# A change to a kernel

A Trainium2 kernel in Tile for eight cores. Each change is traced through the code before it is run; then its result is given, and at the end why.

## The inputs

From the reference program:

~~~python
kernel_name = 'mk_recurrent_d1_jaxref_r4_265dea'
~~~

The reference program's inputs, by name, type and shape, before any split over the cores:

~~~text
L0_attn_x: bfloat16 [8, 512, 256]
L0_attn_W_qkv: bfloat16 [256, 768]
L0_attn_b_qkv: bfloat16 [768]
L0_attn_W_proj: bfloat16 [256, 256]
L0_attn_b_proj: bfloat16 [256]
L0_ffn_gate_w: bfloat16 [7, 256]
L0_ffn_expert_bias: bfloat16 [7]
L0_ffn_sw1: bfloat16 [256, 256]
L0_ffn_sb1: bfloat16 [256]
L0_ffn_sw2: bfloat16 [256, 256]
L0_ffn_sb2: bfloat16 [256]
L0_ffn_rw1: bfloat16 [7, 256, 256]
L0_ffn_rb1: bfloat16 [7, 256]
L0_ffn_rw2: bfloat16 [7, 256, 256]
L0_ffn_rb2: bfloat16 [7, 256]
~~~

## The kernel

This version passes the check below.

~~~python
import concourse.bass as bass
import concourse.tile as tile
from concourse import mybir
from concourse.libnrt import (
    PhysicalAddress,
    get_dma_mask_from_physical,
    logical_to_physical_core_id,
)
from concourse.masks import make_identity
F32 = mybir.dt.float32
BF16 = mybir.dt.bfloat16
AF = mybir.ActivationFunctionType
ALU = mybir.AluOpType
AX = mybir.AxisListType
PSUM = bass.MemoryType.PSUM
DRAM = bass.MemoryType.DRAM
DIAGS = [0, 1, 2, 4, 8, 16, 32, 64, 128, 256]
ND = 10
NEG = -1.0e30
def input_shard_spec():
    return {"L0_attn_x": (("core_a", "core_b", "hbm"), None, None)}
def ap_of(base, pattern, offset=0):
    return bass.AP(tensor=base.tensor, offset=base.offset + offset, ap=pattern)
def kernel(tc: tile.TileContext, ins: dict, outs: list) -> None:
    nc = tc.nc
    V, A, P, T, S = nc.vector, nc.scalar, nc.gpsimd, nc.tensor, nc.sync
    x_d = ins["L0_attn_x"]
    wqkv_d, bqkv_d = ins["L0_attn_W_qkv"], ins["L0_attn_b_qkv"]
    wp_d, bp_d = ins["L0_attn_W_proj"], ins["L0_attn_b_proj"]
    gate_d, eb_d = ins["L0_ffn_gate_w"], ins["L0_ffn_expert_bias"]
    sw1_d, sb1_d = ins["L0_ffn_sw1"], ins["L0_ffn_sb1"]
    sw2_d, sb2_d = ins["L0_ffn_sw2"], ins["L0_ffn_sb2"]
    rw1_d, rb1_d = ins["L0_ffn_rw1"], ins["L0_ffn_rb1"]
    rw2_d, rb2_d = ins["L0_ffn_rw2"], ins["L0_ffn_rb2"]
    out_d = outs[0]
    with (
        tc.tile_pool(name="const", bufs=1) as cp,
        tc.tile_pool(name="work", bufs=1) as wp,
        tc.tile_pool(name="rot", bufs=2) as rp,
        tc.tile_pool(name="dram", bufs=1, space=DRAM) as dp,
        tc.tile_pool(name="psg", bufs=3, space=PSUM) as pg,
        tc.tile_pool(name="psh", bufs=3, space=PSUM) as ph,
        tc.tile_pool(name="pso", bufs=2, space=PSUM) as po,
    ):
        x = wp.tile([128, 4, 256], BF16, name="x")
        xv = x_d[0].rearrange("(b p) c -> p b c", p=128)
        S.dma_start(out=x[:, 0:2], in_=xv[:, 0:2])
        A.dma_start(out=x[:, 2:4], in_=xv[:, 2:4])
        rows = cp.tile([34, 128], BF16, name="rows")
        S.dma_start(out=rows[0:14], in_=gate_d.rearrange("e (k p) -> (e k) p", p=128))
        A.dma_start(
            out=rows[14:18], in_=bqkv_d[0:512].rearrange("(r p) -> r p", p=128)
        )
        wqkv = cp.tile([128, 2, 768], BF16, name="wqkv")
        wqkv_v = wqkv_d.rearrange("(k p) n -> p k n", p=128)
        S.dma_start(out=wqkv[:, 0], in_=wqkv_v[:, 0])
        A.dma_start(out=wqkv[:, 1], in_=wqkv_v[:, 1])
        S.dma_start(out=rows[18:32], in_=rb1_d.rearrange("e (k p) -> (e k) p", p=128))
        A.dma_start(out=rows[32:34], in_=sb1_d[:].rearrange("(k p) -> k p", p=128))
        ebias = cp.tile([128, 7], BF16, name="ebias")
        A.dma_start(out=ebias[:], in_=eb_d[:].partition_broadcast(128))
        b2 = cp.tile([8, 256], BF16, name="b2")
        A.dma_start(out=b2[0:7], in_=rb2_d[:, :])
        A.dma_start(out=b2[7:8], in_=sb2_d[:].rearrange("(o c) -> o c", o=1))
        bp = cp.tile([1, 256], BF16, name="bp")
        A.dma_start(out=bp[:], in_=bp_d[:].rearrange("(o c) -> o c", o=1))
        w1 = cp.tile([128, 16, 256], BF16, name="w1")
        w2 = cp.tile([128, 16, 256], BF16, name="w2")
        S.dma_start(out=w1[:, 14:16], in_=sw1_d.rearrange("(k p) h -> p k h", p=128))
        rw1v = rw1_d.rearrange("e (k p) h -> p (e k) h", p=128)
        rw2v = rw2_d.rearrange("e (k p) h -> p (e k) h", p=128)
        S.dma_start(out=w1[:, 0:6], in_=rw1v[:, 0:6])
        S.dma_start(out=w1[:, 6:14], in_=rw1v[:, 6:14])
        wpr = cp.tile([128, 2, 256], BF16, name="wpr")
        wpv = wp_d.rearrange("(h a d) c -> a d h c", a=2, d=8)
        for a in range(2):
            for d in range(8):
                (S if d % 2 else A).dma_start(
                    out=wpr[d * 16 : (d + 1) * 16, a], in_=wpv[a, d]
                )
        bv = cp.tile([128, 2], BF16, name="bv")
        bvv = bqkv_d[512:768].rearrange("(h a d) -> a d h", a=2, d=8)
        with nc.allow_non_contiguous_dma("256 bias elements"):
            for a in range(2):
                for d in range(8):
                    P.dma_start(
                        out=bv[d * 16 : (d + 1) * 16, a : a + 1],
                        in_=bvv[a, d].rearrange("(h o) -> h o", o=1),
                    )
        S.dma_start(out=w2[:, 14:16], in_=sw2_d.rearrange("(k p) h -> p k h", p=128))
        S.dma_start(out=w2[:, 0:14], in_=rw2v)
        ident = cp.tile([128, 128], BF16, name="ident")
        make_identity(nc, ident[:])
        eps = cp.tile([128, 1], F32, name="eps")
        V.memset(eps[:], 1e-5)
        ones = cp.tile([128, 128], BF16, name="ones")
        P.memset(ones[:], 1.0)
        maskn = cp.tile([128, 2, ND, 16], BF16, name="maskn")
        P.memset(maskn[:], 0.0)
        for i, d in enumerate(DIAGS):
            if d == 0:
                continue
            if d >= 128:
                P.memset(maskn[:, 0 : (2 if d == 256 else 1), i], NEG)
            else:
                P.affine_select(
                    out=maskn[:, 0, i],
                    in_=maskn[:, 0, i],
                    pattern=[[0, 16]],
                    compare_op=ALU.is_ge,
                    fill=NEG,
                    base=-d,
                    channel_multiplier=1,
                )
        hsel = cp.tile([128, 8], BF16, name="hsel")
        P.memset(hsel[:], 1.0)
        P.affine_select(
            out=hsel[:], in_=hsel[:], pattern=[[-16, 8]], compare_op=ALU.is_ge,
            fill=0.0, base=0, channel_multiplier=1,
        )
        P.affine_select(
            out=hsel[:], in_=hsel[:], pattern=[[16, 8]], compare_op=ALU.is_ge,
            fill=0.0, base=15, channel_multiplier=-1,
        )
        kT = wp.tile([128, 2, 768], BF16, name="kT")
        P.memset(kT[:, :, 0:256], 0.0)
        vs = wp.tile([128, 8, 4, 256], BF16, name="vs")
        P.memset(vs[0:64, 1:8, 0, :], 0.0)
        stats = wp.tile([128, 4, 6], F32, name="stats")
        mv = wp.tile([128, 4, 2], F32, name="mv")
        rstd = wp.tile([128, 4], F32, name="rstd")
        xn = wp.tile([128, 4, 256], BF16, name="xn")
        for b in range(4):
            V.bn_stats(out=stats[:, b], in_=x[:, b])
        for b in range(4):
            V.bn_aggr(out=mv[:, b], in_=stats[:, b])
        A.activation(out=rstd[:], in_=mv[:, :, 1], func=AF.Sqrt, bias=eps[:])
        V.reciprocal(out=rstd[:], in_=rstd[:])
        for b in range(4):
            V.tensor_scalar(
                out=xn[:, b],
                in0=x[:, b],
                scalar1=mv[:, b, 0:1],
                scalar2=rstd[:, b : b + 1],
                op0=ALU.subtract,
                op1=ALU.mult,
            )
        xT = wp.tile([128, 2, 512], BF16, name="xT")
        xnT = wp.tile([128, 2, 512], BF16, name="xnT")
        cols = cp.tile([128, 34], F32, name="cols")
        gT = cp.tile([128, 7, 2], BF16, name="gT")
        xT_ps = pg.tile([128, 2, 512], BF16, name="xT_ps", tag="g")
        for b in range(4):
            for k in range(2):
                T.transpose(
                    xT_ps[:, k, b * 128 : (b + 1) * 128],
                    x[:, b, k * 128 : (k + 1) * 128],
                    ident[:],
                )
        A.copy(out=xT[:], in_=xT_ps[:])
        xnT_ps = pg.tile([128, 2, 512], BF16, name="xnT_ps", tag="g")
        for b in range(4):
            for k in range(2):
                T.transpose(
                    xnT_ps[:, k, b * 128 : (b + 1) * 128],
                    xn[:, b, k * 128 : (k + 1) * 128],
                    ident[:],
                )
        V.tensor_copy(out=xnT[:], in_=xnT_ps[:])
        cols_ps = pg.tile([128, 34], BF16, name="cols_ps", tag="g")
        T.transpose(cols_ps[:], rows[:], ident[0:34, 0:34])
        V.tensor_copy(out=cols[:], in_=cols_ps[:])
        V.tensor_copy(out=gT[:].rearrange("p e k -> p (e k)"), in_=cols_ps[:, 0:14])
        qT = wp.tile([128, 2, 512], BF16, name="qT")
        for which in range(2):
            for a in range(2):
                ps = pg.tile([128, 512], F32, name="qk_ps", tag="g")
                for k in range(2):
                    c0 = which * 256 + a * 128
                    T.matmul(
                        ps[:],
                        lhsT=wqkv[:, k, c0 : c0 + 128],
                        rhs=xnT[:, k],
                        start=k == 0,
                        stop=k == 1,
                    )
                dst = qT[:, a, :] if which == 0 else kT[:, a, 256:768]
                bc = cols[:, 14 + which * 2 + a : 15 + which * 2 + a]
                if a == 0:
                    A.activation(out=dst, in_=ps[:], func=AF.Identity, bias=bc)
                else:
                    V.tensor_scalar(
                        out=dst, in0=ps[:], scalar1=bc, scalar2=None, op0=ALU.add
                    )
        for h in range(2):
            ps = pg.tile([128, 2, 256], F32, name="v_ps", tag="g")
            for j in range(2):
                b = h * 2 + j
                for k in range(2):
                    T.matmul(
                        ps[:, j],
                        lhsT=xnT[:, k, b * 128 : (b + 1) * 128],
                        rhs=wqkv[:, k, 512:768],
                        start=k == 0,
                        stop=k == 1,
                    )
            for j in range(2):
                A.copy(
                    out=vs[:, 0, h * 2 + j].rearrange("p (d h) -> p d h", h=16),
                    in_=ps[:, j].rearrange("p (h d) -> p d h", d=16),
                )
        for i in range(1, 8):
            d = DIAGS[i]
            n = (128 - d) // 16 * 16
            pieces = [(d, d + n)] + ([(d + n, 128)] if d + n < 128 else [])
            for lo, hi in pieces:
                S.dma_start(out=vs[lo:hi, i], in_=vs[lo - d : hi - d, 0])
            S.dma_start(out=vs[0:d, i, 1:4], in_=vs[128 - d : 128, 0, 0:3])
        lg_ps = pg.tile([128, 5, 7], F32, name="lg_ps", tag="g")
        for b in range(4):
            for k in range(2):
                T.matmul(
                    lg_ps[:, b],
                    lhsT=xT[:, k, b * 128 : (b + 1) * 128],
                    rhs=gT[:, :, k],
                    start=k == 0,
                    stop=k == 1,
                )
        for k in range(2):
            T.matmul(lg_ps[:, 4], lhsT=ones[:], rhs=gT[:, :, k], start=k == 0, stop=k == 1)
        L = wp.tile([128, 4, 8], F32, name="L")
        comb = wp.tile([128, 4, 8], BF16, name="comb")
        P.memset(L[:], NEG)
        P.memset(comb[:], 1.0)
        r1 = wp.tile([128, 4, 8], F32, name="r1")
        r2 = wp.tile([128, 4, 8], F32, name="r2")
        gsum = wp.tile([128, 7], F32, name="gsum")
        m8 = wp.tile([128, 4, 8], F32, name="m8")
        den = wp.tile([128, 4], F32, name="den")
        bc47 = lambda ap: ap.unsqueeze(2).to_broadcast([128, 4, 7])
        V.tensor_copy(out=gsum[:], in_=lg_ps[:, 4])
        V.tensor_tensor(
            out=r1[:, :, 0:7],
            in0=gsum[:].unsqueeze(1).to_broadcast([128, 4, 7]),
            in1=bc47(mv[:, :, 0]),
            op=ALU.mult,
        )
        V.tensor_tensor(out=r1[:, :, 0:7], in0=lg_ps[:, 0:4], in1=r1[:, :, 0:7], op=ALU.subtract)
        V.tensor_tensor(out=r1[:, :, 0:7], in0=r1[:, :, 0:7], in1=bc47(rstd[:]), op=ALU.mult)
        V.tensor_tensor(
            out=L[:, :, 0:7],
            in0=r1[:, :, 0:7],
            in1=ebias[:].unsqueeze(1).to_broadcast([128, 4, 7]),
            op=ALU.add,
        )
        for b in range(4):
            V.max(out=m8[:, b], in_=L[:, b])
        V.tensor_tensor(
            out=r1[:, :, 0:7], in0=L[:, :, 0:7], in1=bc47(m8[:, :, 0]), op=ALU.subtract
        )
        V.tensor_tensor(
            out=r2[:, :, 0:7], in0=L[:, :, 0:7], in1=bc47(m8[:, :, 1]), op=ALU.is_ge
        )
        A.activation(out=r1[:, :, 0:7], in_=r1[:, :, 0:7], func=AF.Exp)
        V.tensor_tensor(out=r1[:, :, 0:7], in0=r1[:, :, 0:7], in1=r2[:, :, 0:7], op=ALU.mult)
        V.tensor_reduce(out=den[:], in_=r1[:, :, 0:7], axis=AX.X, op=ALU.add)
        V.reciprocal(out=den[:], in_=den[:])
        V.tensor_tensor(out=comb[:, :, 0:7], in0=r1[:, :, 0:7], in1=bc47(den[:]), op=ALU.mult)
        cT_ps = pg.tile([8, 512], BF16, name="cT_ps", tag="g")
        for b in range(4):
            T.transpose(cT_ps[:, b * 128 : (b + 1) * 128], comb[:, b], ident[:])
        combT = wp.tile([8, 512], BF16, name="combT")
        V.tensor_copy(out=combT[:], in_=cT_ps[:])
        comb_dr = dp.tile([7, 512], BF16, name="comb_dr")
        bc = wp.tile([128, 7, 512], BF16, name="bc")
        S.dma_start(out=comb_dr[:], in_=combT[0:7])
        S.dma_start(
            out=bc[:].rearrange("p e t -> p (e t)"),
            in_=comb_dr[:].rearrange("e t -> (e t)").partition_broadcast(128),
        )
        wn = wp.tile([128, 4, ND, 16], BF16, name="wn")
        for g in range(2):
            sc = pg.tile([128, 2, ND, 16], F32, name="sc", tag="g")
            if g == 0:
                T.matmul(
                    sc[:].rearrange("p b d h -> p (b d h)"),
                    lhsT=ident[:],
                    rhs=maskn[:].rearrange("p b d h -> p (b d h)"),
                    start=True,
                    stop=False,
                    skip_group_check=True,
                )
            for i, d in enumerate(DIAGS):
                lo = max(g * 256, d // 128 * 128)
                hi = (g + 1) * 256
                if lo >= hi:
                    continue
                pr = rp.tile([128, 2, 256], BF16, name="pr", tag="pr", bufs=4)
                V.tensor_tensor(
                    out=pr[:, :, 0 : hi - lo],
                    in0=qT[:, :, lo:hi],
                    in1=kT[:, :, 256 + lo - d : 256 + hi - d],
                    op=ALU.mult,
                )
                for b in range(lo // 128, hi // 128):
                    for a in range(2):
                        T.matmul(
                            sc[:, b - g * 2, i, a * 8 : (a + 1) * 8],
                            lhsT=pr[:, a, b * 128 - lo : (b + 1) * 128 - lo],
                            rhs=hsel[:],
                            start=g > 0,
                            stop=True,
                            skip_group_check=True,
                        )
            mx = rp.tile([128, 2, 16], F32, name="mx", tag="mx")
            V.tensor_reduce(
                out=mx[:], in_=sc[:].rearrange("p b d h -> p b h d"), axis=AX.X, op=ALU.max
            )
            sx = rp.tile([128, 2, ND, 16], F32, name="sx", tag="sx")
            V.tensor_tensor(
                out=sx[:],
                in0=sc[:],
                in1=mx[:].unsqueeze(2).to_broadcast([128, 2, ND, 16]),
                op=ALU.subtract,
            )
            A.activation(out=sx[:], in_=sx[:], func=AF.Exp, scale=0.25)
            sm = rp.tile([128, 2, 16], F32, name="sm", tag="sm")
            V.tensor_reduce(
                out=sm[:], in_=sx[:].rearrange("p b d h -> p b h d"), axis=AX.X, op=ALU.add
            )
            V.reciprocal(out=sm[:], in_=sm[:])
            V.tensor_tensor(
                out=wn[:, g * 2 : g * 2 + 2],
                in0=sx[:],
                in1=sm[:].unsqueeze(2).to_broadcast([128, 2, ND, 16]),
                op=ALU.mult,
            )
        avT = wp.tile([128, 2, 512], BF16, name="avT")
        for b in range(4):
            prod = rp.tile([128, ND, 256], BF16, name="prod", tag="prod")
            wb = lambda i0, i1: (
                wn[:, b, i0:i1].unsqueeze(2).to_broadcast([128, i1 - i0, 16, 16])
            )
            v4 = lambda ap: ap.rearrange("p i (d h) -> p i d h", h=16)
            for i0, i1 in ((0, 4), (4, 8)):
                V.tensor_tensor(
                    out=v4(prod[:, i0:i1]), in0=v4(vs[:, i0:i1, b]), in1=wb(i0, i1), op=ALU.mult
                )
            nd = 8
            for i, back in ((8, 1), (9, 2)):
                if b >= back:
                    nd = i + 1
                    V.tensor_tensor(
                        out=v4(prod[:, i : i + 1]),
                        in0=v4(vs[:, 0:1, b - back]),
                        in1=wb(i, i + 1),
                        op=ALU.mult,
                    )
            ps = pg.tile([128, 2, 128], F32, name="av_ps", tag="g")
            for a in range(2):
                for i in range(nd):
                    T.matmul(
                        ps[:, a],
                        lhsT=prod[:, i, a * 128 : (a + 1) * 128],
                        rhs=ident[:],
                        start=i == 0,
                        stop=i == nd - 1,
                    )
            A.copy(out=avT[:, :, b * 128 : (b + 1) * 128], in_=ps[:])
        pb_ps = pg.tile([1, 256], F32, name="pb_ps", tag="g")
        for a in range(2):
            T.matmul(pb_ps[:], lhsT=bv[:, a : a + 1], rhs=wpr[:, a], start=a == 0, stop=False)
        T.matmul(pb_ps[:], lhsT=ones[0:1, 0:1], rhs=bp[:], start=False, stop=True)
        pbias = cp.tile([1, 256], BF16, name="pbias")
        V.tensor_copy(out=pbias[:], in_=pb_ps[:])
        hT = wp.tile([128, 8, 2, 512], BF16, name="hT")
        for e in (7, 0, 1, 2, 3, 4, 5, 6):
            bcol = 32 if e == 7 else 18 + 2 * e
            for j in range(2):
                ps = ph.tile([128, 512], F32, name="h_ps", tag="h")
                for k in range(2):
                    T.matmul(
                        ps[:],
                        lhsT=w1[:, 2 * e + k, j * 128 : (j + 1) * 128],
                        rhs=xnT[:, k],
                        start=k == 0,
                        stop=k == 1,
                    )
                A.activation(
                    out=hT[:, e, j], in_=ps[:], func=AF.Gelu, bias=cols[:, bcol + j : bcol + j + 1]
                )
            if e < 7:
                (P if e < 5 else V).tensor_tensor(
                    out=hT[:, e],
                    in0=hT[:, e],
                    in1=bc[:, e].unsqueeze(1).to_broadcast([128, 2, 512]),
                    op=ALU.mult,
                )
        o = wp.tile([128, 4, 256], BF16, name="o")
        every = wp.tile([128, 4, 8, 256], BF16, name="every")
        for b in range(4):
            tsl = slice(b * 128, (b + 1) * 128)
            f_ps = po.tile([128, 256], F32, name="f_ps", tag="f")
            T.matmul(f_ps[:], lhsT=combT[:, tsl], rhs=b2[:], start=True, stop=False)
            for e in (7, 0, 1, 2, 3, 4, 5, 6):
                for j in range(2):
                    T.matmul(
                        f_ps[:],
                        lhsT=hT[:, e, j, tsl],
                        rhs=w2[:, 2 * e + j],
                        start=False,
                        stop=e == 6 and j == 1,
                    )
            s_ps = pg.tile([128, 256], F32, name="s_ps", tag="g")
            for a in range(2):
                T.matmul(s_ps[:], lhsT=avT[:, a, tsl], rhs=wpr[:, a], start=a == 0, stop=False)
            T.matmul(s_ps[:], lhsT=ones[0:1, :], rhs=pbias[:], start=False, stop=True)
            gl = rp.tile([128, 256], F32, name="gl", tag="gl")
            A.activation(out=gl[:], in_=f_ps[:], func=AF.Silu)
            V.tensor_tensor(out=gl[:], in0=s_ps[:], in1=gl[:], op=ALU.mult)
            V.tensor_tensor(out=o[:, b], in0=gl[:], in1=x[:, b], op=ALU.add)
        out_v = out_d.rearrange("r (b p) c -> b p r c", p=128)
        with tc.collective(
            replica_groups=[list(range(8))], shared_outs=[every[:]], sems=4
        ) as cc:
            for arm in tc.SwitchCoreId([mybir.EngineType.Pool, mybir.EngineType.SP], n=128):
                rank = arm.logical % 8
                lead = logical_to_physical_core_id(
                    arm.logical - rank, arm.node_id_4, trn_type="TRN2"
                )
                pa = PhysicalAddress.from_phys(lead)
                if rank == 0:
                    cc.wait_entry_barrier(synchronizes=[every[:]])
                for b in range(4):
                    if rank:
                        cc.remote_dma(
                            every[:, b, rank],
                            o[:, b],
                            remote_sem=cc.sems[b],
                            pid=pa.pnc,
                            routing_id=pa.rid,
                            dma_engine_mask=get_dma_mask_from_physical(arm.pa.phys, lead),
                        )
                    else:
                        total = 0
                        for r in range(1, 8):
                            src = logical_to_physical_core_id(
                                arm.logical + r, arm.node_id_4, trn_type="TRN2"
                            )
                            total += get_dma_mask_from_physical(src, lead).bit_count()
                        S.dma_start(out=out_v[b, :, 0], in_=o[:, b])
                        cc.wait_inc(cc.sems[b], total, acquire=[every[:, b]])
                        S.dma_start(out=out_v[b, :, 1:8], in_=every[:, b, 1:8])
~~~

## The check

Each version is built for the chip and then run in the instruction-level simulator with its race detector on. The run must end, and the outputs must be finite and agree with the reference within bounds. A version can fail by a data race, a semaphore race, a deadlock, NaN or inf, wrong values, a read of memory that it has not written, or a refusal by the build. The simulator fills memory that was never written with NaN and refuses most reads of bytes that still belong to an earlier tile. Tile gives a tile its slot at its first write; tiles of one tag take their slots in the order in which the code first writes them, while other ready work may be reordered; a deadlock over slots is found when the kernel is built.

## Change 1, to the kernel above

~~~diff
--- before.py
+++ after.py
@@ -19,8 +19,6 @@
 NEG = -1.0e30
 def input_shard_spec():
     return {"L0_attn_x": (("core_a", "core_b", "hbm"), None, None)}
-def ap_of(base, pattern, offset=0):
-    return bass.AP(tensor=base.tensor, offset=base.offset + offset, ap=pattern)
 def kernel(tc: tile.TileContext, ins: dict, outs: list) -> None:
     nc = tc.nc
     V, A, P, T, S = nc.vector, nc.scalar, nc.gpsimd, nc.tensor, nc.sync
@@ -39,62 +37,75 @@
         tc.tile_pool(name="rot", bufs=2) as rp,
         tc.tile_pool(name="dram", bufs=1, space=DRAM) as dp,
         tc.tile_pool(name="psg", bufs=3, space=PSUM) as pg,
-        tc.tile_pool(name="psh", bufs=3, space=PSUM) as ph,
-        tc.tile_pool(name="pso", bufs=2, space=PSUM) as po,
+        tc.tile_pool(name="psh", bufs=2, space=PSUM) as ph,
+        tc.tile_pool(name="pso", bufs=3, space=PSUM) as po,
+        tc.manual_schedule(engines={mybir.EngineType.Activation}),
     ):
         x = wp.tile([128, 4, 256], BF16, name="x")
         xv = x_d[0].rearrange("(b p) c -> p b c", p=128)
+        rows = cp.tile([36, 128], BF16, name="rows")
+        wqkv = cp.tile([128, 2, 768], BF16, name="wqkv")
+        wqkv_v = wqkv_d.rearrange("(k p) n -> p k n", p=128)
+        w1 = cp.tile([128, 16, 256], BF16, name="w1")
+        w2 = cp.tile([128, 16, 256], BF16, name="w2")
+        wpn = cp.tile([128, 2, 256], BF16, name="wpn")
+        rw1v = rw1_d.rearrange("e (k p) h -> p (e k) h", p=128)
+        rw2v = rw2_d.rearrange("e (k p) h -> p (e k) h", p=128)
         S.dma_start(out=x[:, 0:2], in_=xv[:, 0:2])
         A.dma_start(out=x[:, 2:4], in_=xv[:, 2:4])
-        rows = cp.tile([34, 128], BF16, name="rows")
-        S.dma_start(out=rows[0:14], in_=gate_d.rearrange("e (k p) -> (e k) p", p=128))
-        A.dma_start(
-            out=rows[14:18], in_=bqkv_d[0:512].rearrange("(r p) -> r p", p=128)
-        )
-        wqkv = cp.tile([128, 2, 768], BF16, name="wqkv")
-        wqkv_v = wqkv_d.rearrange("(k p) n -> p k n", p=128)
         S.dma_start(out=wqkv[:, 0], in_=wqkv_v[:, 0])
         A.dma_start(out=wqkv[:, 1], in_=wqkv_v[:, 1])
-        S.dma_start(out=rows[18:32], in_=rb1_d.rearrange("e (k p) -> (e k) p", p=128))
-        A.dma_start(out=rows[32:34], in_=sb1_d[:].rearrange("(k p) -> k p", p=128))
-        ebias = cp.tile([128, 7], BF16, name="ebias")
-        A.dma_start(out=ebias[:], in_=eb_d[:].partition_broadcast(128))
-        b2 = cp.tile([8, 256], BF16, name="b2")
-        A.dma_start(out=b2[0:7], in_=rb2_d[:, :])
-        A.dma_start(out=b2[7:8], in_=sb2_d[:].rearrange("(o c) -> o c", o=1))
-        bp = cp.tile([1, 256], BF16, name="bp")
-        A.dma_start(out=bp[:], in_=bp_d[:].rearrange("(o c) -> o c", o=1))
-        w1 = cp.tile([128, 16, 256], BF16, name="w1")
-        w2 = cp.tile([128, 16, 256], BF16, name="w2")
+        S.dma_start(out=rows[0:14], in_=gate_d.rearrange("e (k p) -> (e k) p", p=128))
+        A.dma_start(out=rows[14:20], in_=bqkv_d[:].rearrange("(r p) -> r p", p=128))
         S.dma_start(out=w1[:, 14:16], in_=sw1_d.rearrange("(k p) h -> p k h", p=128))
-        rw1v = rw1_d.rearrange("e (k p) h -> p (e k) h", p=128)
-        rw2v = rw2_d.rearrange("e (k p) h -> p (e k) h", p=128)
         S.dma_start(out=w1[:, 0:6], in_=rw1v[:, 0:6])
+        S.dma_start(out=wpn[:], in_=wp_d.rearrange("(k p) c -> p k c", p=128))
         S.dma_start(out=w1[:, 6:14], in_=rw1v[:, 6:14])
-        wpr = cp.tile([128, 2, 256], BF16, name="wpr")
-        wpv = wp_d.rearrange("(h a d) c -> a d h c", a=2, d=8)
-        for a in range(2):
-            for d in range(8):
-                (S if d % 2 else A).dma_start(
-                    out=wpr[d * 16 : (d + 1) * 16, a], in_=wpv[a, d]
-                )
-        bv = cp.tile([128, 2], BF16, name="bv")
-        bvv = bqkv_d[512:768].rearrange("(h a d) -> a d h", a=2, d=8)
-        with nc.allow_non_contiguous_dma("256 bias elements"):
-            for a in range(2):
-                for d in range(8):
-                    P.dma_start(
-                        out=bv[d * 16 : (d + 1) * 16, a : a + 1],
-                        in_=bvv[a, d].rearrange("(h o) -> h o", o=1),
-                    )
         S.dma_start(out=w2[:, 14:16], in_=sw2_d.rearrange("(k p) h -> p k h", p=128))
         S.dma_start(out=w2[:, 0:14], in_=rw2v)
-        ident = cp.tile([128, 128], BF16, name="ident")
-        make_identity(nc, ident[:])
+        wide = cp.tile([128, 3, 128], BF16, name="wide")
+        ident = wide[:, 1]
+        V.memset(wide[:], 0.0)
+        P.affine_select(
+            out=ident,
+            in_=ident,
+            pattern=[[-1, 128]],
+            compare_op=ALU.not_equal,
+            fill=1.0,
+            base=0,
+            channel_multiplier=1,
+        )
+        P.dma_start(out=rows[20:34], in_=rb1_d.rearrange("e (k p) -> (e k) p", p=128))
+        P.dma_start(out=rows[34:36], in_=sb1_d[:].rearrange("(k p) -> k p", p=128))
+        ebias = cp.tile([128, 7], BF16, name="ebias")
+        P.dma_start(out=ebias[:], in_=eb_d[:].partition_broadcast(128))
         eps = cp.tile([128, 1], F32, name="eps")
         V.memset(eps[:], 1e-5)
+        warm = cp.tile([128, 512], BF16, name="warm")
+        V.memset(warm[:], 0.0)
         ones = cp.tile([128, 128], BF16, name="ones")
-        P.memset(ones[:], 1.0)
+        V.memset(ones[:], 1.0)
+        kT = wp.tile([128, 2, 768], BF16, name="kT")
+        V.memset(kT[:, :, 0:256], 0.0)
+        vs = wp.tile([128, 8, 4, 256], BF16, name="vs")
+        V.memset(vs[0:64, 1:8, 0, :], 0.0)
+        L = wp.tile([128, 4, 8], F32, name="L")
+        comb = wp.tile([128, 4, 8], BF16, name="comb")
+        V.memset(L[:], NEG)
+        V.memset(comb[:], 1.0)
+        warm_ps = ph.tile([128, 512], F32, name="warm_ps", tag="h")
+        for _ in range(9):
+            T.matmul(warm_ps[:], lhsT=warm[:, 0:128], rhs=warm[:], start=True, stop=True)
+        hsel = cp.tile([128, 8], BF16, name="hsel")
+        P.memset(hsel[:], 1.0)
+        P.affine_select(
+            out=hsel[:], in_=hsel[:], pattern=[[-16, 8]], compare_op=ALU.is_ge,
+            fill=0.0, base=0, channel_multiplier=1,
+        )
+        P.affine_select(
+            out=hsel[:], in_=hsel[:], pattern=[[16, 8]], compare_op=ALU.is_ge,
+            fill=0.0, base=15, channel_multiplier=-1,
+        )
         maskn = cp.tile([128, 2, ND, 16], BF16, name="maskn")
         P.memset(maskn[:], 0.0)
         for i, d in enumerate(DIAGS):
@@ -112,68 +123,65 @@
                     base=-d,
                     channel_multiplier=1,
                 )
-        hsel = cp.tile([128, 8], BF16, name="hsel")
-        P.memset(hsel[:], 1.0)
-        P.affine_select(
-            out=hsel[:], in_=hsel[:], pattern=[[-16, 8]], compare_op=ALU.is_ge,
-            fill=0.0, base=0, channel_multiplier=1,
-        )
-        P.affine_select(
-            out=hsel[:], in_=hsel[:], pattern=[[16, 8]], compare_op=ALU.is_ge,
-            fill=0.0, base=15, channel_multiplier=-1,
-        )
-        kT = wp.tile([128, 2, 768], BF16, name="kT")
-        P.memset(kT[:, :, 0:256], 0.0)
-        vs = wp.tile([128, 8, 4, 256], BF16, name="vs")
-        P.memset(vs[0:64, 1:8, 0, :], 0.0)
+        b2 = cp.tile([8, 256], BF16, name="b2")
+        P.dma_start(out=b2[0:7], in_=rb2_d[:, :])
+        P.dma_start(out=b2[7:8], in_=sb2_d[:].rearrange("(o c) -> o c", o=1))
+        bp = cp.tile([1, 256], BF16, name="bp")
+        P.dma_start(out=bp[:], in_=bp_d[:].rearrange("(o c) -> o c", o=1))
         stats = wp.tile([128, 4, 6], F32, name="stats")
         mv = wp.tile([128, 4, 2], F32, name="mv")
         rstd = wp.tile([128, 4], F32, name="rstd")
         xn = wp.tile([128, 4, 256], BF16, name="xn")
-        for b in range(4):
-            V.bn_stats(out=stats[:, b], in_=x[:, b])
-        for b in range(4):
-            V.bn_aggr(out=mv[:, b], in_=stats[:, b])
-        A.activation(out=rstd[:], in_=mv[:, :, 1], func=AF.Sqrt, bias=eps[:])
-        V.reciprocal(out=rstd[:], in_=rstd[:])
-        for b in range(4):
-            V.tensor_scalar(
-                out=xn[:, b],
-                in0=x[:, b],
-                scalar1=mv[:, b, 0:1],
-                scalar2=rstd[:, b : b + 1],
-                op0=ALU.subtract,
-                op1=ALU.mult,
-            )
         xT = wp.tile([128, 2, 512], BF16, name="xT")
         xnT = wp.tile([128, 2, 512], BF16, name="xnT")
-        cols = cp.tile([128, 34], F32, name="cols")
-        gT = cp.tile([128, 7, 2], BF16, name="gT")
         xT_ps = pg.tile([128, 2, 512], BF16, name="xT_ps", tag="g")
         for b in range(4):
             for k in range(2):
                 T.transpose(
-                    xT_ps[:, k, b * 128 : (b + 1) * 128],
-                    x[:, b, k * 128 : (k + 1) * 128],
-                    ident[:],
-                )
-        A.copy(out=xT[:], in_=xT_ps[:])
-        xnT_ps = pg.tile([128, 2, 512], BF16, name="xnT_ps", tag="g")
-        for b in range(4):
-            for k in range(2):
-                T.transpose(
-                    xnT_ps[:, k, b * 128 : (b + 1) * 128],
-                    xn[:, b, k * 128 : (k + 1) * 128],
-                    ident[:],
-                )
-        V.tensor_copy(out=xnT[:], in_=xnT_ps[:])
-        cols_ps = pg.tile([128, 34], BF16, name="cols_ps", tag="g")
-        T.transpose(cols_ps[:], rows[:], ident[0:34, 0:34])
+                    xT_ps[:, k, b * 128 : (b + 1) * 128], x[:, b, k * 128 : (k + 1) * 128], ident
+                )
+        for g in range(2):
+            bs = (2 * g, 2 * g + 1)
+            gs = slice(2 * g, 2 * g + 2)
+            for b in bs:
+                V.bn_stats(out=stats[:, b], in_=x[:, b])
+            for b in bs:
+                V.bn_aggr(out=mv[:, b], in_=stats[:, b])
+            A.activation(out=rstd[:, gs], in_=mv[:, gs, 1], func=AF.Sqrt, bias=eps[:])
+            V.reciprocal(out=rstd[:, gs], in_=rstd[:, gs])
+            xnT_ps = pg.tile([128, 2, 256], BF16, name="xnT_ps", tag="g")
+            for b in bs:
+                V.tensor_scalar(
+                    out=xn[:, b],
+                    in0=x[:, b],
+                    scalar1=mv[:, b, 0:1],
+                    scalar2=rstd[:, b : b + 1],
+                    op0=ALU.subtract,
+                    op1=ALU.mult,
+                )
+                for k in range(2):
+                    T.transpose(
+                        xnT_ps[:, k, (b - 2 * g) * 128 : (b - 2 * g + 1) * 128],
+                        xn[:, b, k * 128 : (k + 1) * 128],
+                        ident,
+                    )
+            dst = xnT[:, :, g * 256 : (g + 1) * 256]
+            if g == 0:
+                V.tensor_copy(out=dst, in_=xnT_ps[:])
+                A.copy(out=xT[:], in_=xT_ps[:])
+            else:
+                A.copy(out=dst, in_=xnT_ps[:])
+        cols = cp.tile([128, 36], F32, name="cols")
+        gT = cp.tile([128, 7, 2], BF16, name="gT")
+        bv = cp.tile([128, 2], BF16, name="bv")
+        cols_ps = pg.tile([128, 36], BF16, name="cols_ps", tag="g")
+        T.transpose(cols_ps[:], rows[:], ident[0:36, 0:36])
         V.tensor_copy(out=cols[:], in_=cols_ps[:])
         V.tensor_copy(out=gT[:].rearrange("p e k -> p (e k)"), in_=cols_ps[:, 0:14])
+        V.tensor_copy(out=bv[:], in_=cols_ps[:, 18:20])
         qT = wp.tile([128, 2, 512], BF16, name="qT")
-        for which in range(2):
-            for a in range(2):
+        for a in range(2):
+            for which in range(2):
                 ps = pg.tile([128, 512], F32, name="qk_ps", tag="g")
                 for k in range(2):
                     c0 = which * 256 + a * 128
@@ -185,15 +193,15 @@
                         stop=k == 1,
                     )
                 dst = qT[:, a, :] if which == 0 else kT[:, a, 256:768]
-                bc = cols[:, 14 + which * 2 + a : 15 + which * 2 + a]
-                if a == 0:
-                    A.activation(out=dst, in_=ps[:], func=AF.Identity, bias=bc)
+                bcol = cols[:, 14 + which * 2 + a : 15 + which * 2 + a]
+                if which == 0:
+                    A.activation(out=dst, in_=ps[:], func=AF.Identity, bias=bcol)
                 else:
                     V.tensor_scalar(
-                        out=dst, in0=ps[:], scalar1=bc, scalar2=None, op0=ALU.add
+                        out=dst, in0=ps[:], scalar1=bcol, scalar2=None, op0=ALU.add
                     )
         for h in range(2):
-            ps = pg.tile([128, 2, 256], F32, name="v_ps", tag="g")
+            ps = ph.tile([128, 2, 256], F32, name="v_ps", tag="h")
             for j in range(2):
                 b = h * 2 + j
                 for k in range(2):
@@ -204,11 +212,10 @@
                         start=k == 0,
                         stop=k == 1,
                     )
-            for j in range(2):
-                A.copy(
-                    out=vs[:, 0, h * 2 + j].rearrange("p (d h) -> p d h", h=16),
-                    in_=ps[:, j].rearrange("p (h d) -> p d h", d=16),
-                )
+            A.copy(
+                out=vs[:, 0, h * 2 : h * 2 + 2].rearrange("p j (d h) -> p j d h", h=16),
+                in_=ps[:].rearrange("p j (h d) -> p j d h", d=16),
+            )
         for i in range(1, 8):
             d = DIAGS[i]
             n = (128 - d) // 16 * 16
@@ -216,7 +223,47 @@
             for lo, hi in pieces:
                 S.dma_start(out=vs[lo:hi, i], in_=vs[lo - d : hi - d, 0])
             S.dma_start(out=vs[0:d, i, 1:4], in_=vs[128 - d : 128, 0, 0:3])
-        lg_ps = pg.tile([128, 5, 7], F32, name="lg_ps", tag="g")
+        sc = []
+        for g in range(2):
+            sc_g = pg.tile([128, 2, ND, 16], F32, name="sc", tag="g")
+            sc.append(sc_g)
+            if g == 0:
+                T.matmul(
+                    sc_g[:].rearrange("p b d h -> p (b d h)"),
+                    lhsT=ident,
+                    rhs=maskn[:].rearrange("p b d h -> p (b d h)"),
+                    start=True,
+                    stop=False,
+                    skip_group_check=True,
+                )
+            order = [0, 8, 9, 1, 2, 3, 4, 5, 6, 7]
+            for i in order:
+                d = DIAGS[i]
+                lo = max(g * 256, d // 128 * 128)
+                hi = (g + 1) * 256
+                if lo >= hi:
+                    continue
+                on_pool = i in ((0, 1) if g == 0 else (0, 9, 1))
+                pr = rp.tile(
+                    [128, 2, 256], BF16, name="pr", tag="prp" if on_pool else "pr", bufs=4
+                )
+                (P if on_pool else V).tensor_tensor(
+                    out=pr[:, :, 0 : hi - lo],
+                    in0=qT[:, :, lo:hi],
+                    in1=kT[:, :, 256 + lo - d : 256 + hi - d],
+                    op=ALU.mult,
+                )
+                for b in range(lo // 128, hi // 128):
+                    for a in range(2):
+                        T.matmul(
+                            sc_g[:, b - g * 2, i, a * 8 : (a + 1) * 8],
+                            lhsT=pr[:, a, b * 128 - lo : (b + 1) * 128 - lo],
+                            rhs=hsel[:],
+                            start=g > 0,
+                            stop=True,
+                            skip_group_check=True,
+                        )
+        lg_ps = ph.tile([128, 5, 7], F32, name="lg_ps", tag="h")
         for b in range(4):
             for k in range(2):
                 T.matmul(
@@ -228,49 +275,48 @@
                 )
         for k in range(2):
             T.matmul(lg_ps[:, 4], lhsT=ones[:], rhs=gT[:, :, k], start=k == 0, stop=k == 1)
-        L = wp.tile([128, 4, 8], F32, name="L")
-        comb = wp.tile([128, 4, 8], BF16, name="comb")
-        P.memset(L[:], NEG)
-        P.memset(comb[:], 1.0)
-        r1 = wp.tile([128, 4, 8], F32, name="r1")
-        r2 = wp.tile([128, 4, 8], F32, name="r2")
-        gsum = wp.tile([128, 7], F32, name="gsum")
+        lg = wp.tile([128, 5, 7], F32, name="lg")
+        r1 = wp.tile([128, 4, 7], F32, name="r1")
+        r2 = wp.tile([128, 4, 7], F32, name="r2")
         m8 = wp.tile([128, 4, 8], F32, name="m8")
-        den = wp.tile([128, 4], F32, name="den")
+        th = wp.tile([128, 4], F32, name="th")
+        wt = wp.tile([128, 4, 2], F32, name="wt")
         bc47 = lambda ap: ap.unsqueeze(2).to_broadcast([128, 4, 7])
-        V.tensor_copy(out=gsum[:], in_=lg_ps[:, 4])
-        V.tensor_tensor(
-            out=r1[:, :, 0:7],
-            in0=gsum[:].unsqueeze(1).to_broadcast([128, 4, 7]),
+        A.copy(out=lg[:], in_=lg_ps[:])
+        P.tensor_tensor(
+            out=r1[:],
+            in0=lg[:, 4].unsqueeze(1).to_broadcast([128, 4, 7]),
             in1=bc47(mv[:, :, 0]),
             op=ALU.mult,
         )
-        V.tensor_tensor(out=r1[:, :, 0:7], in0=lg_ps[:, 0:4], in1=r1[:, :, 0:7], op=ALU.subtract)
-        V.tensor_tensor(out=r1[:, :, 0:7], in0=r1[:, :, 0:7], in1=bc47(rstd[:]), op=ALU.mult)
-        V.tensor_tensor(
+        P.tensor_tensor(out=r1[:], in0=lg[:, 0:4], in1=r1[:], op=ALU.subtract)
+        P.tensor_tensor(out=r1[:], in0=r1[:], in1=bc47(rstd[:]), op=ALU.mult)
+        P.tensor_tensor(
             out=L[:, :, 0:7],
-            in0=r1[:, :, 0:7],
+            in0=r1[:],
             in1=ebias[:].unsqueeze(1).to_broadcast([128, 4, 7]),
             op=ALU.add,
         )
         for b in range(4):
             V.max(out=m8[:, b], in_=L[:, b])
-        V.tensor_tensor(
-            out=r1[:, :, 0:7], in0=L[:, :, 0:7], in1=bc47(m8[:, :, 0]), op=ALU.subtract
-        )
-        V.tensor_tensor(
-            out=r2[:, :, 0:7], in0=L[:, :, 0:7], in1=bc47(m8[:, :, 1]), op=ALU.is_ge
-        )
-        A.activation(out=r1[:, :, 0:7], in_=r1[:, :, 0:7], func=AF.Exp)
-        V.tensor_tensor(out=r1[:, :, 0:7], in0=r1[:, :, 0:7], in1=r2[:, :, 0:7], op=ALU.mult)
-        V.tensor_reduce(out=den[:], in_=r1[:, :, 0:7], axis=AX.X, op=ALU.add)
-        V.reciprocal(out=den[:], in_=den[:])
-        V.tensor_tensor(out=comb[:, :, 0:7], in0=r1[:, :, 0:7], in1=bc47(den[:]), op=ALU.mult)
-        cT_ps = pg.tile([8, 512], BF16, name="cT_ps", tag="g")
+        V.tensor_tensor(out=th[:], in0=m8[:, :, 0], in1=m8[:, :, 1], op=ALU.subtract)
+        A.activation(out=th[:], in_=th[:], func=AF.Tanh, scale=0.5)
+        V.tensor_scalar(
+            out=wt[:, :, 0], in0=th[:], scalar1=0.5, scalar2=0.5, op0=ALU.mult, op1=ALU.add
+        )
+        V.tensor_scalar(
+            out=wt[:, :, 1], in0=th[:], scalar1=-0.5, scalar2=0.5, op0=ALU.mult, op1=ALU.add
+        )
+        V.tensor_tensor(out=r1[:], in0=L[:, :, 0:7], in1=bc47(m8[:, :, 0]), op=ALU.is_ge)
+        V.tensor_tensor(out=r2[:], in0=L[:, :, 0:7], in1=bc47(m8[:, :, 1]), op=ALU.is_ge)
+        V.tensor_tensor(out=r1[:], in0=r1[:], in1=bc47(th[:]), op=ALU.mult)
+        V.tensor_tensor(out=r2[:], in0=r2[:], in1=bc47(wt[:, :, 1]), op=ALU.mult)
+        V.tensor_tensor(out=comb[:, :, 0:7], in0=r1[:], in1=r2[:], op=ALU.add)
+        cT_ps = ph.tile([8, 512], BF16, name="cT_ps", tag="h")
         for b in range(4):
-            T.transpose(cT_ps[:, b * 128 : (b + 1) * 128], comb[:, b], ident[:])
+            T.transpose(cT_ps[:, b * 128 : (b + 1) * 128], comb[:, b], ident)
         combT = wp.tile([8, 512], BF16, name="combT")
-        V.tensor_copy(out=combT[:], in_=cT_ps[:])
+        A.copy(out=combT[:], in_=cT_ps[:])
         comb_dr = dp.tile([7, 512], BF16, name="comb_dr")
         bc = wp.tile([128, 7, 512], BF16, name="bc")
         S.dma_start(out=comb_dr[:], in_=combT[0:7])
@@ -278,52 +324,50 @@
             out=bc[:].rearrange("p e t -> p (e t)"),
             in_=comb_dr[:].rearrange("e t -> (e t)").partition_broadcast(128),
         )
+        hT = wp.tile([128, 8, 2, 512], BF16, name="hT")
+        gated_on_dve = (5, 6)
+        def first_layer(e, j):
+            bcol = 34 if e == 7 else 20 + 2 * e
+            ps = ph.tile([128, 512], F32, name="h_ps", tag="h")
+            for k in range(2):
+                T.matmul(
+                    ps[:],
+                    lhsT=w1[:, 2 * e + k, j * 128 : (j + 1) * 128],
+                    rhs=xnT[:, k],
+                    start=k == 0,
+                    stop=k == 1,
+                )
+            A.activation(
+                out=hT[:, e, j], in_=ps[:], func=AF.Gelu, bias=cols[:, bcol + j : bcol + j + 1]
+            )
+            if e < 7 and j == 1:
+                (V if e in gated_on_dve else P).tensor_tensor(
+                    out=hT[:, e],
+                    in0=hT[:, e],
+                    in1=bc[:, e].unsqueeze(1).to_broadcast([128, 2, 512]),
+                    op=ALU.mult,
+                )
+        for e in (7, 0, 1):
+            for j in range(2):
+                first_layer(e, j)
         wn = wp.tile([128, 4, ND, 16], BF16, name="wn")
+        sxs = []
         for g in range(2):
-            sc = pg.tile([128, 2, ND, 16], F32, name="sc", tag="g")
-            if g == 0:
-                T.matmul(
-                    sc[:].rearrange("p b d h -> p (b d h)"),
-                    lhsT=ident[:],
-                    rhs=maskn[:].rearrange("p b d h -> p (b d h)"),
-                    start=True,
-                    stop=False,
-                    skip_group_check=True,
-                )
-            for i, d in enumerate(DIAGS):
-                lo = max(g * 256, d // 128 * 128)
-                hi = (g + 1) * 256
-                if lo >= hi:
-                    continue
-                pr = rp.tile([128, 2, 256], BF16, name="pr", tag="pr", bufs=4)
-                V.tensor_tensor(
-                    out=pr[:, :, 0 : hi - lo],
-                    in0=qT[:, :, lo:hi],
-                    in1=kT[:, :, 256 + lo - d : 256 + hi - d],
-                    op=ALU.mult,
-                )
-                for b in range(lo // 128, hi // 128):
-                    for a in range(2):
-                        T.matmul(
-                            sc[:, b - g * 2, i, a * 8 : (a + 1) * 8],
-                            lhsT=pr[:, a, b * 128 - lo : (b + 1) * 128 - lo],
-                            rhs=hsel[:],
-                            start=g > 0,
-                            stop=True,
-                            skip_group_check=True,
-                        )
             mx = rp.tile([128, 2, 16], F32, name="mx", tag="mx")
             V.tensor_reduce(
-                out=mx[:], in_=sc[:].rearrange("p b d h -> p b h d"), axis=AX.X, op=ALU.max
+                out=mx[:], in_=sc[g][:].rearrange("p b d h -> p b h d"), axis=AX.X, op=ALU.max
             )
             sx = rp.tile([128, 2, ND, 16], F32, name="sx", tag="sx")
             V.tensor_tensor(
                 out=sx[:],
-                in0=sc[:],
+                in0=sc[g][:],
                 in1=mx[:].unsqueeze(2).to_broadcast([128, 2, ND, 16]),
                 op=ALU.subtract,
             )
             A.activation(out=sx[:], in_=sx[:], func=AF.Exp, scale=0.25)
+            sxs.append(sx)
+        for g in range(2):
+            sx = sxs[g]
             sm = rp.tile([128, 2, 16], F32, name="sm", tag="sm")
             V.tensor_reduce(
                 out=sm[:], in_=sx[:].rearrange("p b d h -> p b h d"), axis=AX.X, op=ALU.add
@@ -335,8 +379,28 @@
                 in1=sm[:].unsqueeze(2).to_broadcast([128, 2, ND, 16]),
                 op=ALU.mult,
             )
+        wpr = cp.tile([128, 2, 256], BF16, name="wpr")
+        pbias = cp.tile([1, 256], BF16, name="pbias")
+        def projection_constants():
+            ps = pg.tile([128, 2, 256], F32, name="wpr_ps", tag="g")
+            for a in range(2):
+                for k in range(2):
+                    T.matmul(
+                        ps[:, a],
+                        lhsT=wide[:, 1 - k : 3 - k]
+                        .rearrange("p w (h d) -> p d (w h)", d=16)[:, a * 8 : (a + 1) * 8],
+                        rhs=wpn[:, k],
+                        start=k == 0,
+                        stop=k == 1,
+                    )
+            A.copy(out=wpr[:], in_=ps[:])
+            pb_ps = pg.tile([1, 256], F32, name="pb_ps", tag="g")
+            for k in range(2):
+                T.matmul(pb_ps[:], lhsT=bv[:, k : k + 1], rhs=wpn[:, k], start=k == 0, stop=False)
+            T.matmul(pb_ps[:], lhsT=ones[0:1, 0:1], rhs=bp[:], start=False, stop=True)
+            A.copy(out=pbias[:], in_=pb_ps[:])
         avT = wp.tile([128, 2, 512], BF16, name="avT")
-        for b in range(4):
+        def weighted_values(b):
             prod = rp.tile([128, ND, 256], BF16, name="prod", tag="prod")
             wb = lambda i0, i1: (
                 wn[:, b, i0:i1].unsqueeze(2).to_broadcast([128, i1 - i0, 16, 16])
@@ -362,40 +426,25 @@
                     T.matmul(
                         ps[:, a],
                         lhsT=prod[:, i, a * 128 : (a + 1) * 128],
-                        rhs=ident[:],
+                        rhs=ident,
                         start=i == 0,
                         stop=i == nd - 1,
                     )
             A.copy(out=avT[:, :, b * 128 : (b + 1) * 128], in_=ps[:])
-        pb_ps = pg.tile([1, 256], F32, name="pb_ps", tag="g")
-        for a in range(2):
-            T.matmul(pb_ps[:], lhsT=bv[:, a : a + 1], rhs=wpr[:, a], start=a == 0, stop=False)
-        T.matmul(pb_ps[:], lhsT=ones[0:1, 0:1], rhs=bp[:], start=False, stop=True)
-        pbias = cp.tile([1, 256], BF16, name="pbias")
-        V.tensor_copy(out=pbias[:], in_=pb_ps[:])
-        hT = wp.tile([128, 8, 2, 512], BF16, name="hT")
-        for e in (7, 0, 1, 2, 3, 4, 5, 6):
-            bcol = 32 if e == 7 else 18 + 2 * e
-            for j in range(2):
-                ps = ph.tile([128, 512], F32, name="h_ps", tag="h")
-                for k in range(2):
-                    T.matmul(
-                        ps[:],
-                        lhsT=w1[:, 2 * e + k, j * 128 : (j + 1) * 128],
-                        rhs=xnT[:, k],
-                        start=k == 0,
-                        stop=k == 1,
-                    )
-                A.activation(
-                    out=hT[:, e, j], in_=ps[:], func=AF.Gelu, bias=cols[:, bcol + j : bcol + j + 1]
-                )
-            if e < 7:
-                (P if e < 5 else V).tensor_tensor(
-                    out=hT[:, e],
-                    in0=hT[:, e],
-                    in1=bc[:, e].unsqueeze(1).to_broadcast([128, 2, 512]),
-                    op=ALU.mult,
-                )
+        rest = [(e, j) for e in (2, 3, 4, 5, 6) for j in range(2)]
+        for ej in rest[0:3]:
+            first_layer(*ej)
+        projection_constants()
+        weighted_values(0)
+        for ej in rest[3:5]:
+            first_layer(*ej)
+        weighted_values(1)
+        for ej in rest[5:7]:
+            first_layer(*ej)
+        weighted_values(2)
+        for ej in rest[7:10]:
+            first_layer(*ej)
+        weighted_values(3)
         o = wp.tile([128, 4, 256], BF16, name="o")
         every = wp.tile([128, 4, 8, 256], BF16, name="every")
         for b in range(4):
~~~

### Trace

1. Hunks in order.
 - `ap_of` is removed.
 - Pools become psg 3, psh 2, pso 3, and `tc.manual_schedule` is entered for Activation.
 - Loads move; `rows` grows to 36; `wpn` replaces the `wpr`/`bv` DMAs; `wide` holds `ident`; `warm` and `warm_ps` (tag h) are new; memsets move to V.
 - The norm splits into halves `g`, with `xnT_ps` [128,2,256].
 - `cols` becomes 36 wide and `bv` comes from `cols_ps`.
 - The q/k order and evacuating engines change; `v_ps` moves to tag h with one 3-free-dim copy.
 - Scores move up: list `sc`, tags `pr`/`prp`, some products on P.
 - Gating uses `lg`, tanh, `r1`, `r2`, `wt`; `cT_ps` goes to tag h.
 - `first_layer`, `projection_constants` and `weighted_values` become functions, interleaved.

2. PSUM space and `ap_of`. The pools need 3+2+3 = 8 banks, and each partition has 8. The largest tile, `[128, 512]` F32, is 2048 bytes, one bank. No printed line calls `ap_of`.

3. `rows` and its columns. Writers: 0:14 gate, 14:20 `bqkv_d` (768/128 = 6), 20:34 `rb1_d`, 34:36 `sb1_d`; 14+6+14+2 = 36, so the transpose reads only written rows. Readers: `14 + which * 2 + a` gives 14..17; `bcol` is 34 for e=7, 20 for e=0, 32 for e=6 with j=1 at 33. `bv` takes 18:20. The even bf16 count keeps the transpose's pairs aligned.

4. `ident`. `V.memset(wide[:], 0.0)` precedes the `P.affine_select` on block 1. The value p−j is zero only on the diagonal, where `not_equal` fails and 1.0 is filled. Blocks 0 and 2 stay written zeros. `ident[0:36, 0:36]` indexes a 128×128 view.

5. Does the selection matmul rebuild the old `wpr`? For k=0, `wide[:, 1:3]` is identity then zero. The view `p d (w h)` has w step 128 and h step 16, with 8 h per block; 8·16 = 128, so w and h merge into one step-16 dim of 16. Column m = d·16 + w·8 + h picks p = h·16 + a·8 + d at w=0. Thus k=0 fills heads 0–7. For k=1, `wide[:, 0:2]` has the identity at w=1, filling heads 8–15 from row 128 + h·16 + a·8 + d. The old load put row `(h a d)` at partition d·16+h, the same place. The operand takes its partitions from dim 0 and its 8×16 free elements give 128 stationary columns. Groups a=0 and a=1 share a bank but run one after the other, so a's `start` clears only bits of a finished sum; the Trainium skill's PSUM page says data stays.

6. `pbias`. `bv[p,k]` is bias 128k+p and `wpn[p,k]` is projection row 128k+p; the sum is over natural order and equals the old permuted sum. `bp` is loaded on P before.

7. Norm halves. For g=0: stats of b=0,1, Sqrt over `mv[:, 0:2, 1]`, reciprocal, then `xn` and transposes at columns 0 and 128. For g=1 the columns are again 0 and 128 of a fresh tile, copied to `xnT` 256:512. Both halves are written before q/k reads. Tag g holds `xT_ps`, `xnT_ps`0 and, after `A.copy(out=xT[:]...)`, a free slot follows; three slots cover it.

8. `v_ps` copy. Out is `p j d h` with steps 256, 16, 1; in is steps 256, 1, 16. Equal shapes, three free dims. `vs[0:64, 1:8, 0]` still gets zeros, and the shift DMAs fill the rest: for d=1, n=112, pieces (1,113) and (113,128), rows 0:1 for blocks 1:4.

9. Scores. In g=0 the mask matmul starts the bank, then products accumulate; i=9 has lo=256=hi and is skipped, i=8 has lo=128, so b=1 only. In g=1 each slice gets one `start=True` matmul. Slices never accumulate there, so cleared bits lose nothing. Products on P read `qT` and `kT` in SBUF, legal for GpSimd; `kT[:, :, 0:256]` is zeroed. Order of i changes no slice.

10. Gating. `lg` lands in SBUF, so P never sees PSUM. All five rows of `lg_ps` are written before `A.copy`. `L` column 7 keeps NEG. With t = tanh((m0−m1)/2), top-1 gets t + (0.5−0.5t) = 0.5+0.5t, which is sigmoid(m0−m1), and the second gets 0.5−0.5t. The others fail both `is_ge`. Is using `th` rather than `wt[:, :, 0]` on `r1` an error? No: `r2` includes the top entry, so the difference t is exactly what must be added. `wt[:, :, 0]` is simply unread. `comb` column 7 remains 1.0.

11. Can the fixed Activation order deadlock against slots? In code order the live counts are: g at most 2 (`xT_ps` with `xnT_ps`, the two `sc`); h: `warm_ps`, `v_ps`, `lg_ps`, `cT_ps`, `h_ps`, each consumed before the next is needed; `sx` 2 of 2; `prod` and `gl` 1. Each Activation operation depends only on earlier-written code: Exp depends on `sc` and `mx`, Tanh on `m8`, `pbias` on `bv`. Tags fill in code order, so no later tile can take a slot an earlier one needs. `warm_ps` is never read but its last access is its ninth matmul.

12. Names. `bc` inside `first_layer` is the [128,7,512] tile, since the column variable is now `bcol`; the call comes after `bc` is loaded. `xnT`, `cols` and `w1` are written earlier. `rest` has 10 entries, split 0:3, 3:5, 5:7, 7:10, so every e and j runs once; the first loop covers 7, 0, 1. Multiplying at j==1 sees both halves.

13. PSUM engine pairs. `sc` is read by V alone, `lg_ps`, `cT_ps`, `wpr_ps` and `pb_ps` by A alone, `cols_ps` by V alone; T writes before each. No two engines are left unordered on one tile's bank, and live tiles do not share banks.

14. Collective. Its lines are untouched, and `o` and `every` are written as before. The code defining `manual_schedule` is not printed.

15. Weighing. No fault follows from the steps. The riskiest new access is the stationary view of `wide`, closed by the stride merge 8·16 = 128 and the block slice `1 - k : 3 - k`. The remaining doubt is the builder's treatment of that view and of manual scheduling. The forecast is a pass.

Verdict before the run: it passes the check (chance of passing: 80 in 100).

### Result

The version was refused by the build.

~~~text
AssertionError: matmul: the stationary operand (lhsT) lowers to [[384, 128], [1, 8], [16, 16]], which must be a [K, M] pattern with exactly one free dimension (got 3 dims including the partition dim); slice or rearrange lhsT so its free dims merge (the compiler back end: "RHS AP can only have one free dimension")
~~~

## Trying a fix

The build refuses the `wpr_ps` matmul in `projection_constants`: its stationary operand lowers to `[[384, 128], [1, 8], [16, 16]]`. Here 384 is the row of `wide`, 128 the partitions, `[1, 8]` the eight values of d, and `[16, 16]` the merged (w h). Step 5 merged w with h, since 8·16 = 128, but stopped there. The eight d and sixteen (w h) cannot merge, because a merge needs the outer step to be 16·16 = 256 and it is 1. Counting 128 elements does not make one free dimension. Change 1 set this off with the rearranged `lhsT`. A repair must lay the permuted selection out contiguously before the matmul. Copying it once into SBUF keeps the natural load of `wpn`. The other printed `lhsT` operands each have one free step.

~~~diff
--- before.py
+++ after.py
@@ -383,4 +383,10 @@
         pbias = cp.tile([1, 256], BF16, name="pbias")
         def projection_constants():
+            sel = cp.tile([128, 2, 256], BF16, name="sel")
+            for k in range(2):
+                V.tensor_copy(
+                    out=sel[:, k].rearrange("p (d w) -> p d w", w=16),
+                    in_=wide[:, 1 - k : 3 - k].rearrange("p w (h d) -> p d (w h)", d=16),
+                )
             ps = pg.tile([128, 2, 256], F32, name="wpr_ps", tag="g")
             for a in range(2):
@@ -388,6 +394,5 @@
                     T.matmul(
                         ps[:, a],
-                        lhsT=wide[:, 1 - k : 3 - k]
-                        .rearrange("p w (h d) -> p d (w h)", d=16)[:, a * 8 : (a + 1) * 8],
+                        lhsT=sel[:, k, a * 128 : (a + 1) * 128],
                         rhs=wpn[:, k],
                         start=k == 0,
~~~

Each `lhsT` is now 128 adjacent elements of `sel`, so it has one free dimension. Column d·16 + w·8 + h holds the same selection as before, and `a * 128` equals the old start of eight d times sixteen. Both copy sides have shape 128, 16, 16. `sel` adds 1 KiB per partition and no PSUM. The remaining risk is a later fault that the refusal hid, chiefly in the manual Activation order around the collective; a pass is the likelier outcome. Chance of passing: 82 in 100.

The patched version passed the check.

The pass confirms that the build accepts the copy into `sel` and `sel[:, k, a * 128 : (a + 1) * 128]` as `lhsT`, and that the outputs agree with the reference; the patched version was not run on a chip. The patch cures the fault for the check. The try said that a repair must lay the selection out contiguously; that is stricter than the rule, which asks only that the free dimensions merge into one, and loading `wpr` by the sixteen DMAs as before would also avoid the refused operand. The patched matmul no longer reads `wide` directly, and the patch adds two Vector copies and 1 KiB per partition. The same copies could stand right after the `P.affine_select` that fills `ident`.

## Why change 1 failed

The rule comes from the message: without `perf_mode=DoubleRow`, as here, a matmul's `lhsT` must be `[K, M]` with exactly one free dimension, so all its free dimensions must merge into a single step. Before the change no `lhsT` was a rearranged view. Sixteen DMAs put the projection rows into `wpr` in permuted order, and the matmuls read `wpr` only as `rhs`.

On a chip. The build refuses this version, so no program exists and nothing reaches a chip.

The trace in hindsight. Step 5 went wrong. It found the merge of `w` and `h` correctly, then wrote "its 8×16 free elements give 128 stationary columns", taking an element count as sufficient for `lhsT`. That sentence already held the two remaining free dimensions. The stationary operands in the passing kernel, such as `wqkv[:, k, c0 : c0 + 128]`, `xnT[:, k, b * 128 : (b + 1) * 128]` and `bv[:, a : a + 1]`, each have one free dimension, which made this view the odd one out.

Step 15 named the same view as the riskiest access but closed it with the partial merge. The rest of step 5, that the selection rebuilds the old `wpr`, is borne out by the patched version, which keeps the same column order and passes.

To carry over. When a change feeds a rearranged or sliced view to a matmul as `lhsT`, write out its step and count pairs and check that all free dimensions merge into one; a total of 128 columns does not show it.
